# A change to a kernel

A Trainium2 kernel in raw Bass. Each change is traced through the code before it is run; then its result is given, and at the end why.

## The inputs

From the reference program:

~~~python
kernel_name = 'mk_gnn_preln_d2_gnn_r8_310ea3'
~~~

The reference program's inputs, by name, type and shape:

~~~text
x: float32 [6250, 64]
src: int32 [206250]
dst: int32 [206250]
L0_gnn_W1: float32 [64, 128]
L0_gnn_b1: float32 [128]
L0_gnn_W2: float32 [128, 128]
L0_gnn_b2: float32 [128]
L0_gnn_W3: float32 [128, 128]
L0_gnn_b3: float32 [128]
L0_gnn_W4: float32 [128, 64]
L0_gnn_b4: float32 [64]
L1_gnn_WM1: float32 [64, 128]
L1_gnn_bM1: float32 [128]
L1_gnn_WM2: float32 [128, 128]
L1_gnn_bM2: float32 [128]
L1_gnn_WM3: float32 [128, 64]
L1_gnn_bM3: float32 [64]
L1_gnn_WU1: float32 [128, 128]
L1_gnn_bU1: float32 [128]
L1_gnn_WU2: float32 [128, 128]
L1_gnn_bU2: float32 [128]
L1_gnn_WU3: float32 [128, 64]
L1_gnn_bU3: float32 [64]
~~~

## The kernel

This version passes the check below. Parts that the changes do not touch are left out, as marked.

~~~python
import numpy as np
import concourse.bass as bass
from concourse import mybir
from contextlib import ExitStack
FP32 = mybir.dt.float32
BF16 = mybir.dt.bfloat16
I32 = mybir.dt.int32
ALU = mybir.AluOpType
ACT = mybir.ActivationFunctionType
AX = mybir.AxisListType
P = 128
N = 6250
E = 206250
# ... lines 14 to 16 left out
NWP = -(-NW // 4) * 4
NB4 = NWP // 4
NT = -(-E // (P * P))
NCH = -(-E // P)
J = -(-(E // NW) // P) + 3
COLS = NT * P + 40
# ... lines 23 to 35 left out
SKIP = NT * P
# ... lines 37 to 46 left out
    def sem(self, name):
        self.sems.append(self.ctx.enter_context(self.nc.semaphore(f"{self.tag}_{name}")))
        return self.sems[-1]
# ... lines 50 to 55 left out
                def _(pool):
                    for s in self.sems:
                        pool.sem_clear(s)
        return self.ctx.__exit__(*error)
def group_pairs(eng, row):
    return eng.value_load(row[0:1, 2 * NW:2 * NW + 1], min_val=NW // 2 - 2, max_val=GMAX // 2 - 2) + 2
def sort_edges(nc, tag, src, dst, dram, row, left, load_rest):
    with ExitStack() as ctx:
        def sb(name, shape, dt):
            return ctx.enter_context(nc.sbuf_tensor(name, shape, dt))
        key = sb("key", [P, COLS], FP32)
        tile_of = sb("tile_of", [P, COLS], BF16)
        low = sb("low", [P, 2, COLS], BF16)
# ... lines 69 to 84 left out
        with Phase(nc, "columns") as ph:
            tmp = ph.sb
            srow = tmp("srow", [P, NT, P], I32)
            drow = tmp("drow", [P, NT, P], I32)
            bits = tmp("bits", [P, NT, P], I32)
            hi = tmp("hi", [P, NT, P], I32)
            rows = [tmp(n, [P, NT, P], FP32) for n in ("key_row", "tile_row", "slow_row", "dlow_row")]
            dhi = tmp("dhi", [P, NT, P], FP32)
            dmax = tmp("dmax", [P, NT], FP32)
            dmin = tmp("dmin", [P, NT], FP32)
            cid1 = tmp("cid1", [P, NT], FP32)
            wgrid = tmp("wgrid", [P, NW, NT], FP32)
            hit = tmp("hit", [P, 2, NW, NT], FP32)
            ends = tmp("ends", [P, 2, NW], FP32)
            span = tmp("span", [NW, 4], FP32)
            span_i = tmp("span_i", [NW, 2], I32)
            steps = tmp("steps", [NW, NCH // J + 1], FP32)
            stepped = tmp("stepped", [NW, NCH // J + 1], FP32)
            onesf = tmp("onesf", [NW, P], FP32)
            pairs_i = tmp("pairs_i", [1, 2], I32)
            pairs_f = tmp("pairs_f", [1, 1], FP32)
            pt = [ph.ps(f"pt{i}", [P, 4, P]) for i in range(4)]
            pe_ends = ph.ps("pe_ends", [NW, 2, P])
            pe_tot = ph.ps("pe_tot", [P, 1])
            loaded = ph.sem("edges_loaded")
            padded = ph.sem("padding_set")
            consts = ph.sem("constants_ready")
# ... lines 112 to 117 stand in the diff
            table_out = ph.sem("table_written")
            table_in = ph.sem("table_read")
            table_done = ph.sem("table_ready")
            full = E // P
            in_last = full - (NT - 1) * P
            rest = E - full * P
            with nc.Block() as block:
                @block.sync
                def _(sp):
                    sp.wait_ge(padded, 2)
                    for edges, to in ((dst, drow), (src, srow)):
                        sp.dma_start(to[:, 0:NT - 1, :],
                                     edges[0:(NT - 1) * P * P].rearrange("(t c e) -> c t e", c=P, e=P)
                                     ).then_inc(loaded, 16)
                        sp.dma_start(to[0:in_last, NT - 1, :],
                                     edges[(NT - 1) * P * P:full * P].rearrange("(c e) -> c e", e=P)
                                     ).then_inc(loaded, 16)
                        if rest:
                            sp.dma_start(to[in_last:in_last + 1, NT - 1, 0:rest],
                                         edges[full * P:E].rearrange("(c e) -> c e", c=1)
                                         ).then_inc(loaded, 16)
                    load_rest(sp)
                    sp.wait_ge(table_done, 1)
                    sp.dma_start(dram["window"][:].rearrange("(w k) -> w k", k=2),
                                 span_i[:, :]).then_inc(table_out, 16)
                    sp.wait_ge(table_out, 16)
                    sp.dma_start(row[:, 0:2 * NW], dram["window"][:].rearrange("(o k) -> o k", o=1)
                                 ).then_inc(table_in, 16)
                    sp.wait_ge(table_in, 16)
                @block.gpsimd
                def _(pool):
                    nc.gpsimd.memset(drow[:, NT - 1, :], FAR).then_inc(padded, 1)
                    nc.gpsimd.memset(srow[:, NT - 1, :], 0).then_inc(padded, 1)
                    kw = dict(allow_small_or_imprecise_dtypes=True)
                    nc.gpsimd.iota(free[:, :], [[1, P]], 0, 0, **kw).then_inc(consts, 1)
                    nc.gpsimd.iota(part[:, :], [[0, 1]], 0, 1, **kw).then_inc(consts, 1)
                    nc.gpsimd.iota(window_no[:, :], [[1, NW]], 0, 0, **kw).then_inc(consts, 1)
                    nc.gpsimd.iota(minus64w[:, :], [[-64, NW]], 0, 0, **kw).then_inc(consts, 1)
                    nc.gpsimd.iota(cid1[:, :], [[P, NT]], 1, 1, **kw).then_inc(consts, 1)
                    nc.gpsimd.iota(wgrid[:, :, :], [[1, NW], [0, NT]], 0, 0, **kw).then_inc(consts, 1)
                    nc.gpsimd.iota(steps[:, :], [[J, NCH // J + 1]], 0, 0, **kw).then_inc(consts, 1)
                    nc.gpsimd.memset(ones[:, :], 1.0)
                    nc.gpsimd.memset(onesf[:, :], 1.0)
                    nc.gpsimd.memset(key[:, NT * P:COLS], float(FAR))
                    nc.gpsimd.memset(tile_of[:, NT * P:COLS], 0.0)
                    nc.gpsimd.memset(low[:, :, NT * P:COLS], 0.0).then_inc(consts, 1)
                    nc.gpsimd.iota(grid_a[:, :, :], [[1, NW], [0, J]], 0, 0, **kw)
                    nc.gpsimd.iota(tile_rb[:, :], [[RB, NW]], 0, 0, **kw)
                    nc.gpsimd.iota(lane_x[:, 0:1], [[0, 1]], -NW, 1, **kw)
                    nc.gpsimd.iota(grid_k[:, :, :], [[1, P], [0, J]], 0, 0, **kw)
                    nc.gpsimd.iota(grid_x[:, :, :], [[1, MAIN_X], [0, J]], 1, 0, **kw)
                    nc.gpsimd.iota(grid_r[:, :], [[1, SLOTS - MAIN]], MAIN_X + 1, 0, **kw).then_inc(grids, 1)
                @block.vector
                def _(dve):
# ... lines 172 to 178 left out
                    v.tensor_scalar(ident[:, :], free[:, :], part[:, 0:1], None, ALU.is_equal)
                    link(v.tensor_scalar(tri[:, :], free[:, :], part[:, 0:1], None, ALU.is_gt))
                    key_row, tile_row, slow_row, dlow_row = rows
                    dve.wait_ge(loaded, 96 if rest else 64)
                    link(v.tensor_scalar(hi[:, :, :], drow[:, :, :], 7, 6, ALU.logical_shift_right, ALU.logical_shift_left))
                    v.tensor_scalar(key_row[:, :, :], hi[:, :, :], 1.0, None, ALU.mult)
                    link(v.tensor_scalar(bits[:, :, :], srow[:, :, :], 7, None, ALU.logical_shift_right))
                    link(v.tensor_copy(tile_row[:, :, :], bits[:, :, :]))
                    link(v.tensor_scalar(dhi[:, :, :], hi[:, :, :], 1.0 / 64, None, ALU.mult))
                    link(v.tensor_tensor(key_row[:, :, :], key_row[:, :, :], tile_row[:, :, :], ALU.add))
                    link(v.tensor_scalar(bits[:, :, :], srow[:, :, :], 127, None, ALU.bitwise_and))
                    link(v.tensor_scalar(slow_row[:, :, :], bits[:, :, :], 1.0, None, ALU.add))
                    link(v.tensor_scalar(hi[:, :, :], drow[:, :, :], 127, None, ALU.bitwise_and))
                    link(v.tensor_scalar(dlow_row[:, :, :], hi[:, :, :], 1.0, None, ALU.add))
                    rows_done = done[0]
                    assert rows_done == ROWS_DONE
                    v.tensor_reduce(dmax[:, :], dhi[:, :, :], AX.X, ALU.max)
                    link(v.tensor_reduce(dmin[:, :], dhi[:, :, :], AX.X, ALU.min))
                    wide = [P, NW, NT]
                    v.tensor_tensor(hit[:, 0, :, :], dmax[:, None, :].broadcast_to(wide), wgrid[:, :, :], ALU.is_ge)
                    link(v.tensor_tensor(hit[:, 1, :, :], dmin[:, None, :].broadcast_to(wide), wgrid[:, :, :], ALU.is_le))
                    link(v.tensor_scalar(dmax[:, :], cid1[:, :], float(-1 - NT * P), None, ALU.add))
                    v.tensor_tensor(hit[:, 0, :, :], hit[:, 0, :, :], dmax[:, None, :].broadcast_to(wide), ALU.mult)
                    link(v.tensor_tensor(hit[:, 1, :, :], hit[:, 1, :, :], cid1[:, None, :].broadcast_to(wide), ALU.mult))
                    v.tensor_reduce(ends[:, 0, :], hit[:, 0, :, :], AX.X, ALU.min)
                    link(v.tensor_reduce(ends[:, 1, :], hit[:, 1, :, :], AX.X, ALU.max))
                    assert done[0] == ENDS_DONE
                    for t in range(NT):
                        dve.wait_ge(turned, t + 1)
# ... lines 208 to 215 stand in the diff
                    link(v.tensor_scalar(span[:, 0:1], span[:, 0:1], float(NT * P), None, ALU.add))
                    link(v.tensor_tensor(span[:, 2:3], span[:, 1:2], span[:, 0:1], ALU.subtract))
                    link(v.tensor_scalar(stepped[:, :], steps[:, :], span[:, 2:3], None, ALU.is_lt))
                    link(v.tensor_reduce(span[:, 3:4], stepped[:, :], AX.X, ALU.add))
                    link(v.tensor_scalar(span[:, 3:4], span[:, 3:4], 1.0, None, ALU.max))
                    v.tensor_copy(span_i[:, 0:1], span[:, 0:1])
                    v.tensor_copy(span_i[:, 1:2], span[:, 3:4]).then_inc(table_done, 1)
                    v.engine_nop().then_inc(counted, 1)
                    dve.wait_ge(summed, 1)
                    link(v.tensor_scalar(pairs_i[:, 0:1], pe_tot[0:1, :], -3.0, None, ALU.add))
                    link(v.tensor_scalar(pairs_i[:, 1:2], pairs_i[:, 0:1], 1, None, ALU.logical_shift_right))
                    link(v.tensor_copy(pairs_f[:, 0:1], pairs_i[:, 1:2]))
# ... lines 228 to 239 stand in the diff
                    pe.wait_ge(step, ENDS_DONE)
                    for k in range(2):
                        nc.tensor.transpose(pe_ends[:, k, :], ends[:, k, :], ident[:, :]).then_inc(ends_turned, 1)
                    pe.wait_ge(counted, 1)
                    nc.tensor.matmul(pe_tot[:, :], onesf[:, :], span[:, 3:4], start=True, stop=True).then_inc(summed, 1)
        ph = sort_phase
        sb = ph.sb
        def pair(name, shape, dt):
            return [ph.sb(f"{name}{i}", shape, dt) for i in range(2)]
        stage_key = sb("stage_key", [P, 2, J], BF16)
        stage_tile = sb("stage_tile", [P, 2, J], BF16)
        stage_low = sb("stage_low", [P, 2, 2, J], BF16)
        stage_win = sb("stage_win", [P, 2, 1], FP32)
        bucket = sb("bucket", [P, 2, NW, J], BF16)
        bucket_kept = sb("bucket_kept", [P, 2, NW, J], BF16)
        place = pair("place", [P, P, J], BF16)
        cargo = pair("cargo", [P, 2, SLOTS, J], BF16)
        extra = pair("extra", [P, MAIN_X, J], BF16)
        low_main = pair("low_main", [P, 2, J], BF16)
        low_f = sb("low_f", [P, 2, J])
        resets = sb("resets", [P, NW, J])
        ranks = sb("ranks", [P, NW, J])
        picked = sb("picked", [P, NW, J])
        rank = sb("rank", [P, J])
# ... lines 264 to 284 left out
        sem = ph.sem
# ... lines 286 to 326 left out
        with nc.Block() as block:
            @block.scalar
            def _(act):
                registers = {n: act.alloc_register(f"act_{n}") for n in ("number", "column", "column_before", "window_before")}
                def value(name, least, most):
                    return act.snap(registers[name], min_val=least, max_val=most)
                def stage_key_of(col, w):
                    m = value("number", 1, GMAX)
                    act.wait_ge(bucketed, m)
                    nc.scalar.activation(stage_key[:, bass.ds((m + 1) & 1, 1), :].rearrange("p o j -> p (o j)"),
                                         key[:, bass.ds(col, J)], ACT.Identity,
                                         bias=minus64w[:, bass.ds(w, 1)]).then_inc(key_staged, 1)
                def stage_rest(m, col, w):
# ... lines 340 to 344 left out
                    nc.scalar.activation(of(stage_tile), tile_of[:, bass.ds(col, J)], ACT.Identity)
                    nc.scalar.activation(of(stage_win), window_no[:, bass.ds(w, 1)], ACT.Identity)
                    nc.scalar.activation(stage_low[:, bass.ds(b, 1), :, :].rearrange("p o k j -> p (o k) j"), low[:, :, bass.ds(col, J)],
                                         ACT.Identity).then_inc(staged, 1)
                    act.wait_ge(bucketed, m + 2)
                    act.wait_ge(cargoed, m)
                    nc.scalar.activation(bucket_kept[:, bass.ds(b, 1), :, :].rearrange("p o a j -> p (o a j)"),
                                         bucket[:, bass.ds(b, 1), :, :].rearrange("p o a j -> p (o a j)"),
                                         ACT.Identity).then_inc(bucket_copied, 1)
# ... lines 354 to 358 left out
                with act.Fori(0, NW) as w:
                    act.reg_mov(registers["column"], act.value_load(row[0:1, bass.ds(w * 2, 1)], min_val=0, max_val=NT * P))
                    n = act.value_load(row[0:1, bass.ds(w * 2 + 1, 1)], min_val=1, max_val=NCH // J + 1)
                    with act.Fori(0, n):
                        stage_key_of(value("column", 0, SKIP), w)
                        with act.If(value("number", 1, GMAX) > 1):
# ... lines 365 to 369 left out
                lone = act.snap((value("number", 1, GMAX) + 1) & 1, min_val=0, max_val=1)
                with act.If(lone > 0):
                    stage_key_of(SKIP, NW - 1)
                stage_before()
                with act.If(lone > 0):
                    stage_rest(value("number", 1, GMAX), SKIP, NW - 1)
            @block.gpsimd
            def _(pool):
# ... lines 378 to 390 left out
                def cargo_of(g, b, before, behind):
                    pool.wait_ge(rare_ready, g + 1)
                    pool.sem_inc(passed, 1)
                    rare = pool.value_load(meta[b][0:1, 1:2], min_val=0, max_val=RARE_BLOCKS)
# ... lines 395 to 398 left out
                    with pool.If(pool.snap(dirty[b], min_val=0, max_val=1) > 0):
                        nc.gpsimd.memset(cargo[b][:, :, MAIN:SLOTS, :], 0.0).then_inc(zeroed, 1)
                        pool.reg_mov(dirty[b], 0)
                    with pool.If(rare > 0):
                        done = pool.snap(copies, min_val=1, max_val=1 << 20)
# ... lines 404 to 416 left out
                    if behind:
# ... lines 418 to 427 left out
            def _(dve):
# ... lines 429 to 543 left out
                def group(g, b, before, behind):
# ... lines 545 to 550 left out
                    if behind:
# ... lines 552 to 555 left out
                    if behind == 2:
                        to_bucket(g + 2, b)
                    rows_and_slots(g, b, behind == 2)
# ... lines 559 to 568 left out
                v.tensor_tensor(left[:, :], left_f[:, 0:1], left_f[:, 1:2], ALU.max)
            @block.tensor
            def _(pe):
                def base(g, b):
                    pe.wait_ge(bucketed, g + 3)
                    if not (isinstance(g, int) and g < 2):
                        pe.wait_ge(resets_set, g - 1)
                    for j in range(J):
                        nc.tensor.matmul(ps_base[b][:, :], tri[:, :], bucket[:, b, :, j],
                                         start=(j == 0), stop=(j == J - 1))
                    for j in range(J):
                        last = nc.tensor.matmul(ps_cnt[b][:, :], ones[:, :], bucket[:, b, :, j],
                                                start=(j == 0), stop=(j == J - 1))
                    last.then_inc(based, 1)
                def permute(g, b):
                    pe.wait_ge(placed, g + 1)
                    pe.wait_ge(cargoed, g + 3)
                    pe.wait_ge(stage_free_pool, g + 3)
                    pe.wait_ge(sorted_out, g + 1)
                    for j in range(J):
                        last = nc.tensor.matmul(ps_sorted[b][:, :, :], place[b][:, :, j], cargo[b][:, :, :, j],
                                                start=(j == 0), stop=(j == J - 1))
                    last.then_inc(permuted, 1)
                def group(g, b, before, behind):
                    pe.wait_ge(picked_ready, g + 1)
                    pe.wait_ge(picked_by_pool, g + 1)
                    for i in range(NW // 7):
# ... lines 596 to 605 stand in the diff
                n = over_groups(pe, group)
                permute(n * 2 - 1, 1)
            @block.sync
            def _(sp):
                def store_columns(g, b):
                    sp.wait_ge(sorted_out, g + 3)
                    sp.dma_start(dram["main"][bass.ds(g, 1), :, :].rearrange("o p (k s) -> (o p) k s", k=2),
                                 sorted_sb[b][:, :, 0:MAIN]).then_inc(stored[b], 16)
                    sp.dma_start(dram["rare"][bass.ds(g, 1), :, :].rearrange("o p (k s) -> (o p) k s", k=2),
                                 sorted_sb[b][:, :, MAIN:SLOTS]).then_inc(rare_stored[b], 16)
                def store(g, b, before, behind):
                    sp.wait_ge(meta_ready, g + 1)
                    sp.dma_start(dram["meta"][bass.ds(g, 1), :, :].rearrange("o p k -> (o p) k"),
                                 meta[b][:, :]).then_inc(meta_stored[b], 16)
                    if before == 2:
                        store_columns(g - 2, b)
                for b in range(2):
                    sp.sem_inc(stored[b], 16)
                    sp.sem_inc(rare_stored[b], 16)
                n = over_groups(sp, store)
                for b in range(2):
                    store_columns(n * 2 - 2 + b, b)
                for b in range(2):
                    sp.wait_ge(stored[b], n * 16 + 16)
                    sp.wait_ge(rare_stored[b], n * 16 + 16)
                    sp.wait_ge(meta_stored[b], n * 16)
                sp.sem_inc(passed, 1)
def known_pairs(eng, row):
    return eng.value_load(row[0:1, 2 * NW + 1:2 * NW + 2], min_val=NW // 2 - 2, max_val=KEPT // 2 - 2) + 2
# ... lines 635 to 642 left out
def aggregate(nc, tag, dram, row, parts, width, acc, build):
    with Phase(nc, tag) as ph:
# ... lines 645 to 661 left out
        if build:
            grid4 = ph.sb("grid4", [P, P, 4], BF16)
# ... lines 664 to 666 left out
            grid_ready = ph.sem("grid_ready")
# ... lines 668 to 689 left out
        with nc.Block() as block:
            @block.sync
            def _(sp):
# ... lines 693 to 700 left out
                def load_counts(g, b):
                    for p in range(PIECES):
                        cs = slice(p * PIECE * 4, min(MAIN, (p + 1) * PIECE * 4))
# ... lines 704 to 716 left out
            def _(pool):
                if build:
                    nc.gpsimd.iota(grid4[:, :, :], [[1, P], [0, 4]], 1, 0,
                                   allow_small_or_imprecise_dtypes=True).then_inc(grid_ready, 1)
                def fetch_tiles(g, b):
                    pool.wait_ge(meta_in[b], (g - b) * 8 + 16)
                    pool.sem_inc(meta_seen, 1)
                    a = [pool.value_load(metas[b][0:1, NW + x, 0:1], min_val=0, max_val=NW - 1) for x in range(MAIN_X)]
                    if not at_start(g, 2):
                        pool.wait_ge(group_out, g - 1)
                    for x in range(MAIN_X):
                        last = nc.gpsimd.tensor_copy(
                            xtiles[b][:, x, :].bitcast(I32),
                            parts[:, bass.ds(a[x], 1), :, :].rearrange("p o t f -> p (o t f)").bitcast(I32))
                    last.then_inc(tiles_ready, 1)
                over_pairs(pool, row, fetch_tiles)
            @block.vector
            def _(dve):
                v = nc.vector
                wreg = dve.alloc_register(f"{tag}_window")
                def load_window(g, b):
                    dve.wait_ge(meta_in[b], (g - b) * 8 + 16)
                    dve.sem_inc(meta_seen, 1)
                    dve.reg_mov(wreg, dve.value_load(metas[b][0:1, 0, 2:3], min_val=0, max_val=NW - 1))
                def add_group(g, b):
                    w = dve.snap(wreg, min_val=0, max_val=NW - 1)
# ... lines 743 to 748 left out
                def one_hots(g, b):
                    dve.wait_ge(list_in[b], (g - b) * 8 + 16)
                    for k in range(B):
# ... lines 752 to 755 left out
                        v.tensor_tensor(hot[slot(k)][:, :, :, 0:len(c)], grid4[:, None, :, 0:len(c)].broadcast_to(shape),
# ... lines 757 to 765 left out
                if build:
                    dve.wait_ge(grid_ready, 1)
# ... lines 768 to 811 left out
            if build:
                @block.scalar
                def _(act):
                    def copy_counts(g, b):
                        if not at_start(g, 2):
                            act.wait_ge(group_out, g - 1)
                            act.wait_ge(kept[b], (g - b) * 8)
                        for k in range(B):
                            act.wait_ge(cnt_ready, g * B + k + 1)
                            c = columns(k)
                            nc.scalar.activation(cnts[b][:, c.start:c.stop, :], ps_cnts[slot(k)][:, 0:len(c), :],
                                                 ACT.Identity).then_inc(cnt_copied, 1)
                        act.wait_ge(cnt_copied, g * B + B)
                        act.dma_start(dram["counts"][bass.ds(g, 1), :, :].rearrange("o p k -> (o p) k"),
                                      cnts[b][:, :, :].rearrange("p c d -> p (c d)")).then_inc(kept[b], 16)
                    n = over_pairs(act, row, copy_counts)
                    for b in range(2):
                        act.wait_ge(kept[b], n * 16)
                    act.sem_inc(meta_seen, 1)
def aggregate_rest(nc, tag, dram, row, left, parts, width, acc):
    with Phase(nc, tag) as ph:
        meta = ph.sb("meta", [1, P, 4], I32)
        grid4 = ph.sb("grid4", [P, P, 4], BF16)
# ... lines 835 to 840 left out
        grid_ready = ph.sem("grid_ready")
# ... lines 842 to 851 left out
        def over_rest(eng, name, of_group, of_block):
            def registers(what):
                r = eng.alloc_register(f"{tag}_{name}_{what}")
                eng.reg_mov(r, 1)
                return r, lambda: eng.snap(r, min_val=1, max_val=1 << 24)
            (block_r, block_no), (group_r, group_no) = registers("blocks"), registers("groups")
            any_left = eng.value_load(left[0:1, 0:1], min_val=0, max_val=1)
            def groups(lo, hi, first_column, main_blocks):
                with eng.Fori(lo, hi) as g:
                    if name == "sp":
                        for s in seen.values():
                            eng.wait_ge(s, g + 1)
                        eng.dma_start(meta[:, :, :].rearrange("o p k -> o (p k)"),
                                      dram["meta"][bass.ds(g, 1), :, :].rearrange("o p k -> o (p k)")).then_inc(meta_in, 16)
                    eng.wait_ge(meta_in, g * 16 + 16)
                    eng.sem_inc(passed, 1)
                    blocks = eng.value_load(meta[0:1, 0, 1:2], min_val=0, max_val=RARE_BLOCKS) + main_blocks
                    with eng.If(blocks > 0):
                        of_group(g, group_no(), block_no())
                        eng.reg_add(group_r, group_r, 1)
                        with eng.Fori(0, blocks) as t:
                            of_block(t * 4 + first_column, block_no())
                            eng.reg_add(block_r, block_r, 1)
                    eng.sem_inc(seen[name], 1)
            with eng.If(any_left > 0):
                n = known_pairs(eng, row)
                groups(0, n * 2, MAIN, 0)
                more = eng.value_load(row[0:1, 2 * NW + 2:2 * NW + 3], min_val=0, max_val=GMAX)
                with eng.If(more > KEPT):
                    groups(KEPT, more, 0, MAIN_BLOCKS)
# ... lines 882 to 889 stand in the diff
            @block.sync
            def _(sp):
                def load_columns(g, number, m):
                    sp.wait_ge(added, m)
                    sp.dma_start(cols[:, :, 0:MAIN],
                                 dram["main"][bass.ds(g, 1), :, :].rearrange("o p (k s) -> (o p) k s", k=2)).then_inc(cols_in, 16)
                    sp.dma_start(cols[:, :, MAIN:SLOTS],
                                 dram["rare"][bass.ds(g, 1), :, :].rearrange("o p (k s) -> (o p) k s", k=2)).then_inc(cols_in, 16)
                over_rest(sp, "sp", load_columns, lambda column, m: None)
            @block.vector
            def _(dve):
# ... lines 901 to 909 stand in the diff
                    w = dve.snap(wreg, min_val=0, max_val=NW - 1)
                    v.tensor_tensor(hot[:, :, :, :], grid4[:, None, :, :].broadcast_to([P, 2, P, 4]),
                                    cols[:, :, None, bass.ds(column, 4)].broadcast_to([P, 2, P, 4]),
                                    ALU.is_equal).then_inc(hot_ready, 1)
                    dve.wait_ge(block_out, m)
                    v.tensor_reduce(total[:, :], ps_out[:, :, :].rearrange("p t f -> p f t"), AX.X,
                                    ALU.add).then_inc(totalled, 1)
                    dve.wait_ge(totalled, m)
                    to = acc[:, bass.ds(w, 1), :].rearrange("p o f -> p (o f)")
                    v.tensor_tensor(to, to, total[:, :], ALU.add).then_inc(added, 1)
                    dve.wait_ge(added, m + 1)
                    dve.sem_inc(passed, 1)
                over_rest(dve, "dve", start, add_block)
            @block.scalar
            def _(act):
                def copy_counts(column, m):
                    act.wait_ge(cnt_ready, m)
                    nc.scalar.activation(cnts[:, :, :], ps_cnts[:, :, :], ACT.Identity).then_inc(cnt_copied, 1)
                over_rest(act, "act", lambda g, number, m: None, copy_counts)
            @block.tensor
            def _(pe):
                def use(column, m):
                    pe.wait_ge(hot_ready, m)
                    for c in range(4):
                        last = nc.tensor.matmul(ps_cnts[:, c, :], hot[:, 0, :, c], hot[:, 1, :, c], start=True, stop=True)
                    last.then_inc(cnt_ready, 1)
                    tiles = []
                    for c in range(4):
                        a = pe.value_load(meta[0:1, bass.ds(column + c, 1), 0:1].rearrange("o s k -> o (s k)"),
                                          min_val=0, max_val=NW - 1)
                        tiles.append(parts[:, bass.ds(a, 1), :, :].rearrange("p o t f -> p (o t) f"))
                    pe.wait_ge(cnt_copied, m)
                    for c in range(4):
# ... lines 943 to 954 stand in the diff
        self.first, self.rest, self.second, self.third = (
            ph.sem(n) for n in ("part0_ready", "rest_ready", "part1_ready", "part2_ready"))
    def part0(self, act, q, w):
        self.nc.scalar.activation(self.parts[:, w, 0, :], self.x[:, w, :], ACT.Identity).then_inc(self.first, 1)
    def subtract0(self, dve, q, w):
        dve.wait_ge(self.first, q + 1)
        self.nc.vector.tensor_tensor(self.scratch[:, w, :], self.x[:, w, :], self.parts[:, w, 0, :],
                                     ALU.subtract).then_inc(self.rest, 1)
    def part1(self, act, q, w):
        act.wait_ge(self.rest, q + 1)
        self.nc.scalar.activation(self.parts[:, w, 1, :], self.scratch[:, w, :], ACT.Identity).then_inc(self.second, 1)
    def part2(self, pool, q, w):
        pool.wait_ge(self.second, q + 1)
        self.nc.gpsimd.tensor_tensor(self.parts[:, w, 2, :], self.scratch[:, w, :], self.parts[:, w, 1, :],
                                     ALU.subtract).then_inc(self.third, 1)
def normalize(nc, tag, x, out, scratch, parts=None):
    with Phase(nc, tag) as ph:
        stats = ph.sb("stats", [P, 5, NWP])
        eps = ph.sb("eps", [P, 1])
        eps_set = ph.sem("eps_set")
        summed = ph.sem("summed")
        averaged = ph.sem("averaged")
        centred = ph.sem("centred")
        squared = ph.sem("squared")
# ... lines 979 to 987 left out
            def _(dve):
                v = nc.vector
                def total(q, w):
                    v.tensor_reduce(stats[:, 0, w], x[:, w, :], AX.X, ALU.add).then_inc(summed, 1)
                def mean(q, w):
                    dve.wait_ge(summed, q + 1)
                    v.tensor_scalar(stats[:, 1, w], stats[:, 0, w], 1.0 / F, None, ALU.mult).then_inc(averaged, 1)
                def centre(q, w):
                    dve.wait_ge(averaged, q + 1)
                    v.tensor_tensor(out[:, w, :], x[:, w, :], wide(1, w), ALU.subtract).then_inc(centred, 1)
                def squares(q, w):
                    dve.wait_ge(squared, q + 1)
                    v.tensor_reduce(stats[:, 2, w], scratch[:, w, :], AX.X, ALU.add).then_inc(squares_summed, 1)
                def invert(q, w):
                    dve.wait_ge(rooted, q + 1)
                    v.reciprocal(stats[:, 4, w], stats[:, 3, w]).then_inc(inverted, 1)
                def scale(q, w):
                    dve.wait_ge(inverted, q + 1)
                    v.scalar_tensor_tensor(out[:, w, :], out[:, w, :], 0.0, wide(4, w), ALU.max, ALU.mult).then_inc(normalized, 1)
                v.memset(eps[:, :], 1e-5).then_inc(eps_set, 1)
                in_turn([total, mean, centre, squares, invert, scale] +
                        ([lambda q, w: split.subtract0(dve, q, w)] if split else []))
            @block.gpsimd
            def _(pool):
                def square(q, w):
                    pool.wait_ge(centred, q + 1)
                    nc.gpsimd.tensor_tensor(scratch[:, w, :], out[:, w, :], out[:, w, :], ALU.mult).then_inc(squared, 1)
                in_turn([square])
                if split:
                    in_turn([lambda q, w: split.part2(pool, q, w)])
            @block.scalar
            def _(act):
                def root(q, w):
                    act.wait_ge(squares_summed, q + 1)
                    nc.scalar.activation(stats[:, 3, w], stats[:, 2, w], ACT.Sqrt, bias=eps[:, 0:1], scale=1.0 / F).then_inc(rooted, 1)
                def part0(q, w):
                    act.wait_ge(normalized, q + 1)
                    split.part0(act, q, w)
                act.wait_ge(eps_set, 1)
                in_turn([root] + ([part0, lambda q, w: split.part1(act, q, w)] if split else []))
# ... lines 1028 to 1032 left out
            def _(act):
                in_turn([lambda q, w: split.part0(act, q, w), lambda q, w: split.part1(act, q, w)])
            @block.vector
            def _(dve):
                in_turn([lambda q, w: split.subtract0(dve, q, w)])
            @block.gpsimd
            def _(pool):
                in_turn([lambda q, w: split.part2(pool, q, w)])
def perceptron(nc, tag, ident, x, hidden, last, width, finish):
    with Phase(nc, tag) as ph:
# ... lines 1043 to 1052 left out
        turned = ph.sem(f"turned")
        copied = ph.sem(f"turned_copied")
# ... lines 1055 to 1059 left out
        def over_batches(eng, stages, ahead=()):
            def pair(n, now, next_):
                for s in stages:
# ... lines 1063 to 1073 left out
        with nc.Block() as block:
            @block.tensor
            def _(pe):
                def turn(n, b):
# ... lines 1078 to 1081 left out
                    last_.then_inc(turned, 1)
                def layer(m):
                    def run(n, b):
                        if m:
                            pe.wait_ge(relued[m - 1], n + 1)
                        else:
                            pe.wait_ge(copied, n + 3)
# ... lines 1089 to 1100 left out
            def _(pool):
                pool.sem_inc(copied, 2)
                def fetch(n, b):
                    pool.wait_ge(copied, n + 1)
                    nc.gpsimd.tensor_copy(xs[b][:, :, :], x[:, bass.ds(n * 4, 4), :]).then_inc(fetched, 1)
                over_batches(pool, [fetch])
            @block.scalar
            def _(act):
                def relu(m):
                    def run(n, b):
                        act.wait_ge(product[m], n + 1)
                        nc.scalar.activation(hid[b][m][:, :], ps_h[b][:, :], ACT.Relu, bias=hidden[m][1]).then_inc(relued[m], 1)
                    return run
                over_batches(act, [relu(m) for m in range(len(hidden))])
            @block.vector
            def _(dve):
                dve.sem_inc(finished, 2)
                def copy(n, b):
                    dve.wait_ge(turned, n + 1)
                    nc.vector.tensor_copy(xt[b][:, :].rearrange("p (c e) -> p c e", c=4), ps_t[b][:, :, :]).then_inc(copied, 1)
                def end(n, b):
                    dve.wait_ge(last_product, n + 1)
                    finish(dve, n, ps_f[b], finishing).then_inc(finished, 1)
                over_batches(dve, [copy, end], (copy,))
# ... lines 1125 to 1128 left out
def gnn(nc, a, out):
    with ExitStack() as ctx:
# ... lines 1131 to 1140 left out
        left = sb("left", [1, 1], I32)
        ident = sb("identity", [P, P])
        xres = sb("xres", [P, NWP, F])
        feat = sb("feat", [P, NWP, H])
# ... lines 1145 to 1158 left out
        with nc.sbuf_tensor("ramp", [P, P], FP32) as ramp, nc.sbuf_tensor("lane", [P, 1], FP32) as lane, nc.Block() as block:
            @block.gpsimd
            def _(pool):
                nc.gpsimd.memset(xres[:, whole:NWP, :], 0.0).then_inc(zeroed, 1)
                kw = dict(allow_small_or_imprecise_dtypes=True)
                nc.gpsimd.iota(ramp[:, :], [[1, P]], 0, 0, **kw).then_inc(idx, 1)
                nc.gpsimd.iota(lane[:, :], [[0, 1]], 0, 1, **kw).then_inc(idx, 1)
            @block.vector
            def _(dve):
                dve.wait_ge(idx, 2)
                nc.vector.tensor_scalar(ident[:, :], ramp[:, :], lane[:, 0:1], None, ALU.is_equal).then_inc(idx, 1)
                dve.wait_ge(idx, 3)
# ... lines 1171 to 1183 left out
        sort_edges(nc, "sort", a["src"], a["dst"], dram, row, left, load_rest)
        parts = sb("parts", [P, NWP, 3, H], BF16)
        parts64 = parts[:, :, :, :].rearrange("p w t f -> p (w t f)")[:, 0:NWP * 3 * F].rearrange(
            "p (w t f) -> p w t f", t=3, f=F)
        scratch = sb("scratch", [P, NWP, H])
# ... lines 1189 to 1203 left out
            def _(sp):
                sp.wait_ge(loaded, 16 * loads)
        normalize(nc, "norm0", xres[:, :, :], h64, scratch[:, :, 0:F], parts64)
        aggregate(nc, "sum0", dram, row, parts64, F, h64, build=True)
        aggregate_rest(nc, "sum0r", dram, row, left, parts64, F, h64)
# ... lines 1209 to 1212 left out
        aggregate_rest(nc, "sum1r", dram, row, left, parts[:, :, :, :], H, feat[:, :, :])
# ... lines 1214 to 1222 left out
        aggregate_rest(nc, "sum2r", dram, row, left, parts64, F, z64)
# ... lines 1224 to 1229 left out
            def _(sp):
                sp.dma_start(out[0:whole * P, :].rearrange("(w p) f -> p w f", p=P), xres[:, 0:whole, :]).then_inc(stored, 16)
                sp.dma_start(out[whole * P:N, :], xres[0:N - whole * P, whole, :]).then_inc(stored, 16)
                sp.wait_ge(stored, 32)
# ... lines 1234 to 1244 left out
        def _(dve):
            nc.vector.memset(x, 0.0)
# ... lines 1247 to 1259 left out
~~~

## The check

Each version is built for the chip and then run in the instruction-level simulator with its race detector on. The run must end, and the outputs must be finite and agree with the reference within bounds. A version can fail by a data race, a semaphore race, a deadlock, NaN or inf, wrong values, a read of memory that it has not written, or a refusal by the build. The simulator fills memory that was never written with NaN and refuses most reads of bytes that still belong to an earlier tile. The race detector takes semaphore waits and drains, with what follows from them, as order. Queue order serves between TensorE's matmuls and transposes, except in the row-tile case below; on another engine it does not order a compute instruction's write after an earlier compute instruction's read, whatever the distance. It also counts as data races, when nothing orders them, two engines on one PSUM bank and 32-partition quadrant, reads included; two matmuls from different row tiles of one tiling mode into one bank and quadrant; and two Pool instructions in which different Q7 cores both read or both write the same 16 partitions, the cores being counted from each operand's start partition. A wait on an engine's compute instruction covers its earlier compute instructions. Most reads of SBUF or PSUM bytes last written under another tensor's name are refused, padding included.

## Change 1, to the kernel above

~~~diff
--- before.py
+++ after.py
@@ -112,6 +112,7 @@
             step = ph.sem("vector_steps")
             turned = ph.sem("columns_turned")
             copied = ph.sem("columns_copied")
+            low_copied = ph.sem("low_copied")
             ends_turned = ph.sem("ends_turned")
             counted = ph.sem("groups_counted")
             summed = ph.sem("groups_summed")
@@ -208,8 +209,7 @@
                         c = slice(t * P, (t + 1) * P)
                         b = pt[t % 4]
                         v.tensor_copy(key[:, c], b[:, 0, :])
-                        v.tensor_copy(tile_of[:, c], b[:, 1, :])
-                        v.tensor_copy(low[:, :, c], b[:, 2:4, :]).then_inc(copied, 1)
+                        v.tensor_copy(tile_of[:, c], b[:, 1, :]).then_inc(copied, 1)
                     dve.wait_ge(ends_turned, 2)
                     v.tensor_reduce(span[:, 0:1], pe_ends[:, 0, :], AX.X, ALU.min)
                     link(v.tensor_reduce(span[:, 1:2], pe_ends[:, 1, :], AX.X, ALU.max))
@@ -228,12 +228,18 @@
                     v.tensor_copy(row[:, 2 * NW:2 * NW + 1], pairs_f[:, 0:1])
                     v.tensor_scalar(row[:, 2 * NW + 1:2 * NW + 2], pairs_f[:, 0:1], float(KEPT // 2 - 2), None, ALU.min)
                     v.tensor_scalar(row[:, 2 * NW + 2:2 * NW + 3], pairs_f[:, 0:1], 2.0, 4.0, ALU.mult, ALU.add).then_inc(table_done, 1)
+                @block.scalar
+                def _(act):
+                    for t in range(NT):
+                        act.wait_ge(turned, t + 1)
+                        nc.scalar.activation(low[:, :, t * P:(t + 1) * P], pt[t % 4][:, 2:4, :], ACT.Identity).then_inc(low_copied, 1)
                 @block.tensor
                 def _(pe):
                     pe.wait_ge(step, ROWS_DONE)
                     for t in range(NT):
                         if t >= 4:
                             pe.wait_ge(copied, t - 3)
+                            pe.wait_ge(low_copied, t - 3)
                         for k in range(4):
                             last = nc.tensor.transpose(pt[t % 4][:, k, :], rows[k][:, t, :], ident[:, :])
                         last.then_inc(turned, 1)
@@ -596,10 +602,10 @@
                         end = nc.tensor.matmul(ps_rank[:, :, :], ident[:, :], picked[:, 7 * i:7 * i + 7, :],
                                                start=(i == 0), stop=(i == NW // 7 - 1))
                     end.then_inc(summed, 1)
+                    if behind == 2:
+                        base(g + 2, b)
                     if before:
                         permute(g - 1, 1 - b)
-                    if behind == 2:
-                        base(g + 2, b)
                 pe.sem_inc(permuted, 2)
                 for b in range(2):
                     base(b, b)
@@ -882,8 +888,10 @@
         with nc.Block() as block:
             @block.gpsimd
             def _(pool):
-                nc.gpsimd.iota(grid4[:, :, :], [[1, P], [0, 4]], 1, 0,
-                               allow_small_or_imprecise_dtypes=True).then_inc(grid_ready, 1)
+                any_left = pool.value_load(left[0:1, 0:1], min_val=0, max_val=1)
+                with pool.If(any_left > 0):
+                    nc.gpsimd.iota(grid4[:, :, :], [[1, P], [0, 4]], 1, 0,
+                                   allow_small_or_imprecise_dtypes=True).then_inc(grid_ready, 1)
                 for s in seen.values():
                     pool.sem_inc(s, 1)
                 pool.sem_inc(added, 1)
@@ -901,9 +909,9 @@
                 v = nc.vector
                 wreg = dve.alloc_register(f"{tag}_window")
                 dve.reg_mov(wreg, 0)
-                dve.wait_ge(grid_ready, 1)
                 def start(g, number, m):
                     dve.reg_mov(wreg, dve.value_load(meta[0:1, 0, 2:3], min_val=0, max_val=NW - 1))
+                    dve.wait_ge(grid_ready, 1)
                     dve.wait_ge(cols_in, number * 32)
                     dve.sem_inc(passed, 1)
                 def add_block(column, m):
@@ -943,12 +951,12 @@
                         last = nc.tensor.matmul(ps_out[:, :, :], cnts[:, c, :], tiles[c], start=(c == 0), stop=(c == 3))
                     last.then_inc(block_out, 1)
                 over_rest(pe, "pe", lambda g, number, m: None, use)
-QUARTERS = [slice(NWP * i // 4, NWP * (i + 1) // 4) for i in range(4)]
+SHARES = [slice(NWP * i // 3, NWP * (i + 1) // 3) for i in range(3)]
 def in_turn(stages):
-    for t in range(len(QUARTERS) + len(stages) - 1):
+    for t in range(len(SHARES) + len(stages) - 1):
         for s in reversed(range(len(stages))):
-            if 0 <= t - s < len(QUARTERS):
-                stages[s](t - s, QUARTERS[t - s])
+            if 0 <= t - s < len(SHARES):
+                stages[s](t - s, SHARES[t - s])
 class Splitter:
     def __init__(self, nc, ph, x, parts, scratch):
         self.nc, self.x, self.parts, self.scratch = nc, x, parts, scratch
~~~

### Trace

1. The diff, hunk by hunk.
- Hunk 1: adds semaphore `low_copied` to phase "columns".
- Hunk 2: VectorE drops the copy into `low`; `copied` now rides on the `tile_of` copy from `b[:, 1, :]`.
- Hunk 3: a new ScalarE block copies `pt[t % 4][:, 2:4, :]` into `low[:, :, t*P:(t+1)*P]` after `turned >= t+1` and increments `low_copied`; TensorE also waits `low_copied >= t-3` before reusing `pt[t % 4]`.
- Hunk 4: in TensorE's `group`, `base(g + 2, b)` moves ahead of `permute(g - 1, 1 - b)`; touches `ps_base`, `ps_cnt`, `ps_sorted`, and `bucketed`, `resets_set`, `based`, `placed`, `cargoed`, `permuted`.
- Hunk 5: in `aggregate_rest`, the iota into `grid4` and `grid_ready` go under `pool.If(any_left > 0)`, with a Pool load of `left`.
- Hunk 6: VectorE's `wait_ge(grid_ready, 1)` moves into `start`.
- Hunk 7: `in_turn` runs over three `SHARES` of `NWP` in place of four `QUARTERS`.

2. Sizes. `P * P` = 16384 and `E` = 206250. 12 × 16384 = 196608 is below `E`, 13 × 16384 = 212992 is above, so `NT` = 13 and `t` runs 0 to 12. `COLS` = 1664 + 40 = 1704. Each `pt[i]` has shape `[P, 4, P]` and is filled by transposes of the FP32 `rows` tiles. The dtype default inside `ph.ps` is left out. The Trainium skill, "PSUM — Partial Sum Buffer", states that a transpose writes its input dtype uncast, so the elements are 4 bytes: 4 × 128 × 4 = 2048 bytes per partition, the size of one bank. All 128 partitions are used, so each tile covers the four quadrants.

3. Are the new operands legal? `nc.scalar.activation(low[:, :, t * P:(t + 1) * P], pt[t % 4][:, 2:4, :], ACT.Identity)` reads PSUM on ScalarE, shape `[128, 2, 128]`, starting at byte 1024 of the tile, a multiple of 4. It writes bf16 into SBUF, shape `[128, 2, 128]`, with later steps of 1704 and 1 elements inside a row of 3408. ScalarE has a PSUM read port. The values are `& 127` plus 1, at most 128, exact in bf16. The build has nothing to refuse in this line.

4. Is ScalarE's read ordered after the writer? `last.then_inc(turned, 1)` sits on the fourth transpose of trip `t`, and a wait on an engine's compute instruction covers its earlier compute instructions. `act.wait_ge(turned, t + 1)` asks 1 at `t` = 0, 7 at `t` = 6, 13 at `t` = 12. `turned` has one incrementing engine. Slices 2 and 3 are written under the name `pt{t % 4}` before the read.

5. Is the reuse of `pt` ordered after both readers? At `t` = 4 TensorE rewrites `pt0` after `copied >= 1` and `low_copied >= 1`, the reads of trip 0. At `t` = 8 it waits for 5 and 5, the reads of trip 4; at `t` = 12 for 9 and 9, the reads of trip 8. `copied` follows the `tile_of` copy and covers the `key` copy before it. No cycle forms: trip `t - 4` of both readers needs only `turned >= t - 3`, which was issued earlier. The writes into `low` cover columns 0 to 1663, Pool's memset covers `low[:, :, NT * P:COLS]`, columns 1664 to 1703, disjoint bytes. The consecutive activations write disjoint columns too.

6. Are the two readers of one `pt` tile ordered with each other? At `t` = 0:
- VectorE: `dve.wait_ge(turned, t + 1)`, then `v.tensor_copy(key[:, c], b[:, 0, :])` reads bytes 0 to 511 of `pt0`, and the `tile_of` copy reads bytes 512 to 1023.
- ScalarE: `act.wait_ge(turned, t + 1)`, then reads bytes 1024 to 2047 of `pt0`.

The ScalarE loop holds no wait on `copied`, and the printed VectorE loop holds no wait on `low_copied`. The only path from one to the other runs through TensorE: `copied >= 1` and `low_copied >= 1` precede the transposes of trip 4, which orders trip 0's reads before trip 4's reads, not with each other. VectorE's steps before its loop (`link` up to `ENDS_DONE`) may delay it in time, but none of them waits on ScalarE. The same page of the Trainium skill warns that a ScalarE read and a VectorE read of one bank and quadrant collide even at disjoint columns, and the check counts two engines on one bank and quadrant as a data race, reads included.

7. Could the two halves lie in different banks? That needs a bank boundary at byte 1024 of every `pt[i]`. The placement lines of `ph.ps` are left out. The four `pt` tiles are the first PSUM tiles allocated in the printed phase, each exactly 2048 bytes, so bank-aligned placement puts each into one bank. Only an offset of exactly 1024 bytes would separate the readers; any other offset leaves a slice of each in a common bank. Nothing printed produces such an offset. The unordered pair occurs on trip 0 and on all 13 trips, in all four quadrants, and it does not depend on the data.

8. Hunk 4. `base(g + 2, b)` waits `bucketed >= g + 5` and `resets_set >= g + 1`, now before `permute(g - 1, 1 - b)` increments `permuted`. Does VectorE need that `permuted` before it reaches `to_bucket(g + 2, b)` or the increment of `resets_set`? Those waits are in lines 429 to 555, which are left out. The block belongs to the sort phase, after "columns".

9. Hunks 5 and 6. `left` is written by `v.tensor_tensor(left[:, :], left_f[:, 0:1], left_f[:, 1:2], ALU.max)` in the sort block, an earlier block than Pool's new load. With `any_left` = 0 the iota is skipped, and `start` is reached only through `groups` under `eng.If(any_left > 0)`, so nobody waits on `grid_ready` or reads `grid4`. With `any_left` = 1 the iota raises `grid_ready` to 1, and `start` runs as `of_group` before any `add_block` reads `grid4`. The wait closes the read. One loose end: if no group has `blocks > 0`, the increment is never waited on before `pool.sem_clear`, and the ordering in `Phase.__exit__` is left out.

10. Hunk 7. 6250 rows need 49 windows of 128 (48 × 128 = 6144), which gives `NWP` = 52; the definition of `NW` is left out. The shares are 0:17, 17:34, 34:52 and cover all 52. Each stage increments once per share and waits `q + 1` for `q` = 0, 1, 2. With `reversed` stages, stage `s` of share `q` is issued at `t = q + s`, after stage `s - 1` of that share. Pool's three `square` calls need only `centred`, so its later `part2` calls block nothing. Whether a left-out line still names `QUARTERS` or waits for a count of 4 cannot be told from the printed lines.

11. Weighing. The unordered ScalarE and VectorE reads of one `pt` bank (steps 6 and 7) arise on every schedule, in the first phase of `sort_edges`, ahead of the open questions in steps 8, 9 and 10, which are only possible and rest on left-out lines. The forecast is a data race: a PSUM bank conflict on `pt0` at trip 0.

Verdict before the run: it fails with a data race (chance of passing: 3 in 100).

### Result

The version failed with a data race.

~~~text
PsumBankConflict: PSUM bank conflict (core 0): DVE READ(columns_pt0) and the earlier Activation READ(columns_pt0) both use PSUM bank 0, partitions 0-31, and nothing orders them: the earlier instruction is Activation instruction #1 and engine DVE is only synchronized with Activation instructions through #0.
Prior Instruction I-242 : ACT Activation wait:S[columns_columns_turned]>=1 out=[dt.bfloat16@low_set:[[3408, 128], [1704, 2], [1, 128]]] in=[dt.float32@columns_pt0_set+256:[[512, 128], [1, 256]], 0, 1, 0] func=ActivationFunctionType.Identity  update:S[columns_low_copied]++1
Current Instruction I-174 : DVE TensorCopy wait:S[columns_columns_turned]>=1 out=[dt.float32@key_set:[[1704, 128], [1, 128]]] in=[dt.float32@columns_pt0_set:[[512, 128], [1, 128]]] 
~~~

## Trying a fix

Step 6 found this fault. DVE I-174 is the `key` copy from `pt0`, and Activation I-242 is the read feeding `low`; both wait for `columns_columns_turned` at 1 only. ScalarE must wait for the matching `copied` count; TensorE's `low_copied` wait orders later VectorE reads.

~~~diff
--- before.py
+++ after.py
@@ -233,4 +233,5 @@
                     for t in range(NT):
                         act.wait_ge(turned, t + 1)
+                        act.wait_ge(copied, t + 1)
                         nc.scalar.activation(low[:, :, t * P:(t + 1) * P], pt[t % 4][:, 2:4, :], ACT.Identity).then_inc(low_copied, 1)
                 @block.tensor
~~~

For each trip ScalarE now reads after both VectorE copies, and trip `t + 4` starts after `low_copied` reaches `t + 1`, so both directions are ordered. VectorE waits on `turned` alone in this loop, so the added wait forms no cycle. The remaining risk is a fault hidden behind this one: the earlier `base(g + 2, b)` could deadlock, or a left-out line could still name `QUARTERS`. Passing remains likely. Chance of passing: 80 in 100.

The patched version passed the check.

The run confirms that this order clears the conflict and that the rest of the change passes with it; the patched version was not run on a chip. It cures the fault: ScalarE reads a tile after both VectorE copies. It gives up the overlap of the two engines on one tile, while ScalarE may still copy one tile as VectorE copies the next. The opposite order, VectorE waiting for `low_copied`, would need a wait before the `key` copy.

## Why change 1 failed

The Trainium skill, "PSUM — Partial Sum Buffer", gives the rule that decides the case: two engines may not use one bank and quadrant at once, reads and disjoint columns included. Before the change VectorE was the sole reader of each `pt` tile.

By that page a chip is harmed where the reads overlap in time: error status 1004 and wrong data read (not run).

The trace in hindsight. Steps 6 and 7 decided the case, and both hold. Step 10's clause that each stage waits `q + 1` is too wide, since `total` waits for nothing.

Steps 2 and 7 rested on the left-out `ph.ps`; the message settles them for `columns_pt0`, which has float32 rows of 512 elements. Step 6's "none of them waits on ScalarE" rested partly on left-out VectorE lines; the message confirms that this pair has no order. Step 10 inferred `NWP` = 52 without the definition of `NW`.

The trace named no second fault, and none showed. The patched version keeps the moved `base`, the conditional iota and `SHARES`, so the doubts of steps 8 to 10 are settled for the check on these inputs, not for the chip.

To carry over. When a PSUM evacuation is shared between ScalarE and VectorE, work out the bank and quadrant that each engine reads and, where both are the same, look for a wait or a chain of waits that orders one reader after the other. A common wait on the TensorE producer does not order them, and different columns of one bank do not separate them.
